# A change to a kernel

A Trainium2 kernel in raw Bass. Each change is traced through the code before it is run; then its result is given, and at the end why.

## The inputs

The reference program's inputs, by name, type and shape:

~~~text
x: float32 [128, 32, 512]
itok_B_78_3631: int32 [128]
itok_B_0_15: int32 [128]
itok_B_2_6: int32 [128]
L0_cond_log_dt: float32 [32]
L0_cond_C: float32 [32, 64, 2]
L0_cond_log_A_real: float32 [32, 64]
L0_cond_A_imag: float32 [32, 64]
L0_cond_D: float32 [32]
L1_cond_weights: float32 [16, 32, 32]
L2_cond_weights: float32 [16, 32, 32]
L3_cond_W_gate: float32 [1376, 512]
L3_cond_W_up: float32 [1376, 512]
L3_cond_W_down: float32 [512, 1376]
L3_cond_A_gate: float32 [1, 16, 16, 512]
L3_cond_B_gate: float32 [1, 16, 1376, 16]
L3_cond_A_up: float32 [1, 16, 16, 512]
L3_cond_B_up: float32 [1, 16, 1376, 16]
L3_cond_A_down: float32 [1, 16, 16, 1376]
L3_cond_B_down: float32 [1, 16, 512, 16]
~~~

## The kernel

This version passes the check below. Parts that the changes do not touch are left out, as marked.

~~~python
import math
from contextlib import ExitStack
import concourse.bass as bass
from concourse import mybir
ALU = mybir.AluOpType
ACT = mybir.ActivationFunctionType
F32 = mybir.dt.float32
F32R = mybir.dt.float32r
I32 = mybir.dt.int32
SP, ACTE = mybir.EngineType.SP, mybir.EngineType.Activation
B, C, T = 128, 32, 512
NS = 64
NCOND = 16
F = 1376
NA, RANK = 16, 16
P = 128
KT = T // P
FT = -(-F // P)
FTAIL = F - (FT - 1) * P
FP = FT * P
UI, UN = 32, T // 32
GB = P // C
NG = 2
BB = NG * GB
TB = BB * C
NBLK = B // BB
WGU = 2 * KT * FP
TN = GB * C
NT = B // GB
PAIRS = ((8, 11), (0, 4), (4, 8))
FW = {q: min(b * P, F) - a * P for q, (a, b) in enumerate(PAIRS)}
NAG = 2 * GB * RANK
KW = 2 * F + NAG
OFF_U = F + NAG
NAD = GB * RANK
DW = NAD + T + NAD
DH = (NAD + T) // 2
WA, WAD, WB, WBD = RANK * 2 * KT, RANK * FT, FT * 2 * P, T
WDJ = ((0, 4), (4, 8), (8, 11))
NW = 2 * KT + len(WDJ)
ROUND = 12582912.0
PIC = 3.1415925
# ... lines 43 to 46 left out
K_ID, K_BLK = 0, 128
K_N = 384
K_T, K_PU, K_PV, K_S = 0, 512, 528, 560
K_PN = 568
UCOLS, VCOLS = C * UN, C * UI
X_SB = UCOLS
X_SBH = UCOLS + C
X_COS = UCOLS + 2 * C
X_CB = X_COS + UCOLS
X_V = X_CB + C
X_N = X_V + VCOLS
def cond_resid_kernel(nc, xT, x, lens, idx, ssm, dskip, cst, cstp, w1t, w2, wall, ta, tad, tb, tbd, out):
    kpad = nc.dram_tensor("kpad", (C, P + T), F32, kind="Internal").ap()
    x1p = nc.dram_tensor("x1p", (B * C, T), F32, kind="Internal").ap()
    tm_d = nc.dram_tensor("tm_d", (NCOND, C, 2, C), F32, kind="Internal").ap()
    x1p_bct = x1p.rearrange("(b c) t -> b c t", c=C)
    ctx = ExitStack()
    with ctx:
        def sem(name):
            return ctx.enter_context(nc.semaphore(name))
        def sbin(stack):
            return lambda name, shape, dt=F32: stack.enter_context(nc.sbuf_tensor(name, shape, dt))
        ps = ctx.enter_context(nc.psum_tensor("ps", [P, 8, 512], F32))
# ... lines 70 to 76 left out
        def split_buffers(name, shape):
            hi = sbin(ctx)(name + "_hi", shape, F32R)
            with ExitStack() as raw_only:
                raw = sbin(raw_only)(name + "_raw", shape)
            return hi, raw, sbin(ctx)(name + "_lo", shape, F32R)
        sb = sbin(ctx)
        cs = sb("cs", [P, 2 * P])
        ixs = sb("ixs", [1, 2 * B], I32)
        leni = sb("leni", [P, 1], I32)
        lenf = sb("lenf", [P, 1])
        odd = sb("odd", [P, 1])
        mask4 = sb("mask4", [P, GB])
        wbd = sb("wbd", [P, 2, 2, P], F32R)
# ... lines 90 to 93 left out
        sb = sbin(prep)
# ... lines 95 to 103 left out
        kf = sb("kf", [UN, C, UI])
        wms = sb("wms", [C, NCOND, 2, C])
        w1s = sb("w1s", [C, NCOND, C])
        w2s = sb("w2s", [C, NCOND, C])
        prep.close()
        sb = sbin(conv)
        us = [sb("us_hi", [P, 4, KT * B], F32R), sb("us_lo", [P, 4, KT * B], F32R)]
        ts_ = [sb("ts_hi", [P, 4, T], F32R), sb("ts_lo", [P, 4, T], F32R)]
        yo = sb("yo", [P, 4, T])
        tr = sb("tr", [P, 4, T])
        ur = sb("ur", [P, 4, KT * B])
        mk = sb("mk", [P, T])
        conv.close()
        sb = sbin(ctx)
        mask = sb("mask", [P, GB * RANK])
        braw = sb("braw", [P, 4 * 2 * P])
        bst = sb("bst", [P, 2, 4 * 2 * P], F32R)
        bdraw = sb("bdraw", [P, T])
        bdst = sb("bdst", [P, T], F32R)
        agraw = sb("agraw", [P, GB * WA])
        adraw = sb("adraw", [P, GB * WAD])
        x1_hi, xa, x1_lo = split_buffers("x1", [P, T])
        x1s = [x1_hi, x1_lo]
        xb = sb("xb", [P, T])
        x3n = sb("x3n", [P, 2, T])
        x3s = [sb("x3_hi", [P, KT, TN], F32R), sb("x3_lo", [P, KT, TN], F32R)]
        act_t = sb("act_t", [P, T])
        ats = [sb("at_hi", [P, T], F32R), sb("at_lo", [P, T], F32R)]
        tm = sb("tm", [P, 2, P])
        ts2 = [sb("t_hi", [P, 2, P], F32R), sb("t_lo", [P, 2, P], F32R)]
        tdm = sb("tdm", [P, P])
        tds = [sb("td_hi", [P, P], F32R), sb("td_lo", [P, P], F32R)]
        outb = sb("outb", [P, T])
        names = """pk cst cstp small lens w12 zer kf kst kout wm wms tst u0 u1 tt0 tt1
            a1 da dch ph ex tg kuv kps uhi thi usp0 usp1 usp2 usp3 tsp0 tsp1 tsp2 tsp3 whi wlo wlv y0 y1 y2 y3
            ev0 ev1 ev2 ev3 yst0 yst1 done wz msk
            xin xsum x1hi x1lo wbd x3mm x3n x3t x3hi x3lo
            ag aghi aglo ad adhi adlo b bhi blo bd bdhi bdlo
            bfree la tm tmt thi2 tlo2 gu silu mul att ahi alo td tdm tdt tdhi tdlo accd evac ost""".split() + [
            f"wl{n}" for n in range(NW)]
        s = {n: sem("s_" + n) for n in names}
        def at(eng, value):
            return value if isinstance(value, int) else eng.snap(value)
        ident = cs[:, K_ID:K_ID + P]
        tvals = csp[:, K_T:K_T + T]
        def load_toeplitz(eng, h, p):
            src = kpad[bass.ds(h, 2), 0:T] if not isinstance(h, int) else kpad[h:h + 2, 0:T]
            src = bass.AP(src.tensor, src.offset, [[1, P], [P + T, 2], [1, T]])
            eng.dma_start(tr[:, 2 * p:2 * p + 2, :], src).then_inc(s[f"tt{p}"], 16)
        def entries(engine, i, which, count, lo, hi):
            row = ixs[0:1, bass.ds((i * 2 + which) * BB + lo, hi - lo)]
            _, values = nc.values_load_multi_w_load_instructions(row, engines=(engine,), min_val=0, max_val=count - 1)
            return [bass.ds(v, 1) for v in values]
        pu = csp[:, K_PU:K_PU + UN]
        pv = csp[:, K_PV:K_PV + UI]
        def outer(eng, dst, col, powers, n):
            return eng.tensor_tensor(dst.rearrange("p (h n) -> p h n", n=n),
                                     sm[:, col, :].unsqueeze(2).to_broadcast([P, C, n]),
                                     powers.unsqueeze(1).to_broadcast([P, C, n]), ALU.mult)
        def w_part(gate_up, down, n):
            if n < 2 * KT:
                u, k = n // KT, n % KT
                return gate_up[:, k, u * OFF_U:u * OFF_U + F]
            j0, j1 = WDJ[n - 2 * KT]
            return down[:, j0:j1, NAD:NAD + T]
        def w_hbm(n):
            if n < 2 * KT:
                return wall[:, n * FP:n * FP + F]
            j0, j1 = WDJ[n - 2 * KT]
            return wall[:, WGU + j0 * T:WGU + j1 * T].rearrange("p (j t) -> p j t", t=T)
        def ad_slot(tile, p):
            o = (NAD + T) * p
            return tile[:, :, o:o + NAD]
        def ag_view(tile, u):
            o = F + u * NAD
            return tile[:, :, o:o + NAD].rearrange("p k (b r) -> p k b r", r=RANK)
        def ag_from(u):
            return agraw[:].rearrange("p (b r u k) -> p u k b r", b=GB, u=2, k=KT)[:, u]
        def ad_view(tile, p):
            return ad_slot(tile, p).rearrange("p j (b r) -> p j b r", r=RANK)
        def ad_from():
            return adraw[:].rearrange("p (b r j) -> p j b r", b=GB, j=FT)
        def b_view(p, q):
            n = PAIRS[q][1] - PAIRS[q][0]
            return bst[:, (p + q) % 2, 0:n * 2 * P].rearrange("p (u j f) -> p j u f", u=2, f=P)
        def b_from(q):
            n = PAIRS[q][1] - PAIRS[q][0]
            return braw[:, 0:n * 2 * P].rearrange("p (j u f) -> p j u f", u=2, f=P)
        block = ctx.enter_context(nc.Block())
        @block.sync
        def _(sp):
            sp.dma_start(pk[:], ssm).then_inc(s["pk"], 16)
            sp.dma_start(csp[:], cstp).then_inc(s["cstp"], 16)
            sp.dma_start(cs[:], cst[:, 0:2 * P]).then_inc(s["cst"], 16)
            sp.dma_start(w1s[:], w1t).then_inc(s["w12"], 16)
            sp.dma_start(w2s[:], w2).then_inc(s["w12"], 16)
            sp.dma_start(dsk[:], dskip).then_inc(s["small"], 16)
            sp.dma_start(leni[:], lens).then_inc(s["lens"], 16)
            sp.dma_start(ixs[:], idx).then_inc(s["small"], 16)
            for p in range(2):
                sp.dma_start(ur[:, 2 * p:2 * p + 2, :], xT[2 * p:2 * p + 2].rearrange("c p w -> p c w")
                             ).then_inc(s[f"u{p}"], 16)
            for n in range(NW - 1):
# ... lines 207 to 212 left out
            def load_wbd(t, e, p):
                if t is not None:
                    sp.wait_ge(s["x3mm"], t)
                for b in range(GB):
                    p0, p1 = b * C, (b + 1) * C
                    sp.dma_start(wbd[p0:p1, p, :, p0:p1].bitcast(F32), tm_d[e[b]].rearrange("a c l d -> (a c) l d")
                                 ).then_inc(s["wbd"], 16)
            load_wbd(None, entries(SP, 0, 1, NCOND, 0, GB), 0)
            def conv_io(it, first, last):
                nxt = [at(sp, it * 4 + 4 + 2 * p) for p in range(2)]
                here = [at(sp, it * 4 + 2 * p) for p in range(2)]
                def load_u(p):
                    sp.wait_ge(s[f"usp{2 * p}"], it + 1)
                    sp.wait_ge(s[f"usp{2 * p + 1}"], it + 1)
                    sp.dma_start(ur[:, 2 * p:2 * p + 2, :],
                                 xT[bass.ds(nxt[p], 2)].rearrange("c p w -> p c w")).then_inc(s[f"u{p}"], 16)
# ... lines 229 to 231 left out
                for p in range(2):
# ... lines 233 to 239 left out
                    sp.wait_ge(s[f"ev{2 * p + 1}"], it + 1)
                    sp.dma_start(x1p_bct[:, bass.ds(here[p], 2), :], yo[:, 2 * p:2 * p + 2, :]
                                 ).then_inc(s[f"yst{p}"], 16)
            conv_io(0, True, False)
            with sp.Fori(1, C // 4 - 1) as it:
                conv_io(it, False, False)
            conv_io(C // 4 - 1, False, True)
            sp.wait_ge(s["yst0"], 16 * C // 4)
            sp.wait_ge(s["yst1"], 16 * C // 4)
            sp.wait_ge(s["done"], 3)
            def load_x(t, first=False):
                row = at(sp, t * TN)
                if not first:
                    sp.wait_ge(s["x3mm"], t)
                sp.dma_start(xa[:], x1p[bass.ds(row, TN), :]).then_inc(s["xin"], 16)
                sp.dma_start(xb[:], x[bass.ds(row, TN), :]).then_inc(s["xin"], 16)
            def load_ag(t, e, first=False):
                if not first:
                    sp.wait_ge(s["aglo"], t)
                for b in range(GB):
                    sp.dma_start(agraw[:, b * WA:(b + 1) * WA], ta[e[b]].rearrange("a p w -> (a p) w")
                                 ).then_inc(s["ag"], 16)
            def load_ad(t, e, first=False):
                if not first:
                    sp.wait_ge(s["adlo"], t)
                for b in range(GB):
                    sp.dma_start(adraw[:, b * WAD:(b + 1) * WAD], tad[e[b]].rearrange("a p w -> (a p) w")
                                 ).then_inc(s["ad"], 16)
            def load_b(t, e, q, first=False):
                if not first:
                    sp.wait_ge(s["blo"], t * 3 + q)
                    sp.sem_inc(s["bfree"], 1)
                o, w = PAIRS[q][0] * 2 * P, (PAIRS[q][1] - PAIRS[q][0]) * 2 * P
                for b in range(GB):
                    rows = tb[e[b], :, o:o + w].rearrange("a k w -> (a k) w")
                    sp.dma_start(braw[b * 2 * RANK:(b + 1) * 2 * RANK, 0:w],
                                 rows.unsqueeze(1).to_broadcast([RANK, 2, w])).then_inc(s["b"], 16)
            def load_bd(t, e, first=False):
                if not first:
                    sp.wait_ge(s["bdlo"], t)
                for b in range(GB):
                    rows = tbd[e[b]].rearrange("a k w -> (a k) w")
                    sp.dma_start(bdraw[b * 2 * RANK:(b + 1) * 2 * RANK, :],
                                 rows.unsqueeze(1).to_broadcast([RANK, 2, T])).then_inc(s["bd"], 16)
            def store_out(t):
                row = at(sp, t * TN)
                sp.wait_ge(s["evac"], t + 1)
                sp.dma_start(out[bass.ds(row, TN), :], outb[:]).then_inc(s["ost"], 16)
            def tile_io(t, p, here, there, mixes, first=False, last=False):
                load_b(t, here, 1)
                if not last:
                    load_x(t + 1)
                    load_ag(t + 1, there)
                    load_ad(t + 1, there)
                    load_wbd(t if not first else None, mixes, 1 - p)
                load_b(t, here, 2)
                if not last:
                    load_b(t + 1, there, 0)
                if not first:
                    store_out(t - 1)
                if not last:
                    load_bd(t + 1, there)
            def block_io(i, first=False, last=False):
                here = entries(SP, i, 0, NA, 0, BB)
                there = None if last else entries(SP, i + 1, 0, NA, 0, GB)
                mixes = entries(SP, i, 1, NCOND, GB, BB)
                after = None if last else entries(SP, i + 1, 1, NCOND, 0, GB)
                if first:
                    load_x(0, True)
                    load_ag(0, here[0:GB], True)
                    load_b(0, here[0:GB], 0, True)
                    load_ad(0, here[0:GB], True)
                    load_bd(0, here[0:GB], True)
                tile_io(i * 2, 0, here[0:GB], here[GB:], mixes, first=first)
                tile_io(i * 2 + 1, 1, here[GB:], there, after, last=last)
            block_io(0, first=True)
            with sp.Fori(1, NBLK - 1) as i:
                block_io(i)
            block_io(NBLK - 1, last=True)
            store_out(NT - 1)
            sp.wait_ge(s["ost"], 16 * NT)
        @block.gpsimd
        def _(pool):
            nc.gpsimd.memset(zer[:], 0.0).then_inc(s["zer"], 1)
            nc.gpsimd.memset(wbd[:].bitcast(F32), 0.0).then_inc(s["wz"], 1)
            pool.wait_ge(s["da"], 1)
            pool.wait_ge(s["cstp"], 16)
            outer(nc.gpsimd, ex[:, 0:UCOLS], 2, pu, UN)
            outer(nc.gpsimd, ex[:, UCOLS:], 2, pv, UI).then_inc(s["ex"], 1)
            pool.wait_ge(s["w12"], 32)
            pool.wait_ge(s["cst"], 16)
            idc = cs[0:C, K_ID:K_ID + C].unsqueeze(1).to_broadcast([C, NCOND, C])
            nc.gpsimd.tensor_tensor(w1s[:], w1s[:], idc, ALU.add).then_inc(s["kst"], 1)
            nc.gpsimd.tensor_tensor(w2s[:], w2s[:], idc, ALU.add).then_inc(s["kst"], 1)
            def w_low(n):
                pool.wait_ge(s["whi"], n + 1)
                nc.gpsimd.tensor_tensor(w_part(wg_lo, wd_lo, n), w_part(wg_raw, wd_raw, n),
                                        w_part(wg_hi, wd_hi, n).bitcast(F32), ALU.subtract).then_inc(s["wlo"], 1)
            w_low(0)
            pool.wait_ge(s["tg"], 1)
# ... lines 340 to 342 left out
            def lows(it):
                for k in range(4):
                    pool.wait_ge(s["thi"], it * 4 + k + 1)
                    nc.gpsimd.tensor_tensor(ts_[1][:, k, :], tr[:, k, :], ts_[0][:, k, :].bitcast(F32),
                                            ALU.subtract).then_inc(s[f"tsp{k}"], 1)
            with pool.Fori(0, C // 4) as it:
                lows(it)
# ... lines 350 to 354 left out
            pool.wait_ge(s["done"], 3)
            sub = nc.gpsimd.tensor_tensor
            def x_sum(t):
                pool.wait_ge(s["xin"], (t + 1) * 32)
                sub(xa[:], xa[:], xb[:], ALU.add).then_inc(s["xsum"], 1)
            def x1_low(t):
                pool.wait_ge(s["x1hi"], t + 1)
                sub(x1_lo[:], xa[:], x1_hi[:].bitcast(F32), ALU.subtract).then_inc(s["x1lo"], 1)
            def ag_low(t):
                pool.wait_ge(s["aghi"], t + 1)
                for u in range(2):
                    last = sub(ag_view(wg_lo, u), ag_from(u), ag_view(wg_hi, u).bitcast(F32), ALU.subtract)
                last.then_inc(s["aglo"], 1)
            def ad_low(t, p):
                pool.wait_ge(s["adhi"], t + 1)
                sub(ad_view(wd_lo, p), ad_from(), ad_view(wd_hi, p).bitcast(F32), ALU.subtract).then_inc(s["adlo"], 1)
            def b_low(t, p, q):
                pool.wait_ge(s["bhi"], t * 3 + q + 1)
                v = b_view(p, q)
                sub(v, b_from(q), v.bitcast(F32), ALU.subtract).then_inc(s["blo"], 1)
            def bd_low(t):
                pool.wait_ge(s["bdhi"], t + 1)
                sub(bdst[:], bdraw[:], bdst[:].bitcast(F32), ALU.subtract).then_inc(s["bdlo"], 1)
            x_sum(0)
            x1_low(0)
            ag_low(0)
            w_low(9)
            w_low(10)
            b_low(0, 0, 0)
            ad_low(0, 0)
            def tile_lows(t, p, last=False):
                if not last:
                    x_sum(t + 1)
                b_low(t, p, 1)
                if not last:
                    ag_low(t + 1)
                    x1_low(t + 1)
                b_low(t, p, 2)
                if not last:
                    ad_low(t + 1, 1 - p)
                bd_low(t)
                if not last:
                    b_low(t + 1, 1 - p, 0)
            with pool.Fori(0, NBLK - 1) as i:
                tile_lows(i * 2, 0)
                tile_lows(i * 2 + 1, 1)
            tile_lows(NT - 2, 0)
            tile_lows(NT - 1, 1, last=True)
        @block.scalar
        def _(act):
            def w_high(chunks):
                for n in chunks:
                    act.wait_ge(s[f"wl{n}"], 16)
                    nc.scalar.activation(w_part(wg_hi, wd_hi, n), w_part(wg_raw, wd_raw, n), ACT.Copy
                                         ).then_inc(s["whi"], 1)
            act.wait_ge(s["zer"], 1)
            act.dma_start(kpad[:, 0:P - 1], zer[:, 0:P - 1]).then_inc(s["kout"], 16)
            act.wait_ge(s["ex"], 1)
            nc.scalar.activation(sm[:, 4, :], sm[:, 2, :], ACT.Tanh, scale=0.5).then_inc(s["a1"], 1)
            nc.scalar.activation(ex[:], ex[:], ACT.Exp).then_inc(s["a1"], 1)
            w_high((0,))
            act.wait_ge(s["ph"], 1)
            for lo, hi, off in ((0, X_COS, None), (X_COS, X_V, K_S + 4), (X_V, X_N, K_S + 3)):
                last = nc.scalar.activation(xs[:, lo:hi], xs[:, lo:hi], ACT.Sin,
                                            **({} if off is None else {"bias": csp[:, off:off + 1]}))
            last.then_inc(s["tg"], 1)
            act.wait_ge(s["wm"], 1)
            wm3 = wmp.rearrange("c (s d) -> c s d", d=C)
            nc.scalar.activation(wms[:, :, 0, :].bitcast(F32R), wm3, ACT.Copy).then_inc(s["wms"], 1)
            w_high(range(1, NW - 1))
            act.wait_ge(s["kf"], 1)
            act.dma_start(kpad[:, P - 1:P - 1 + T].rearrange("h (i j) -> i h j", j=UI), kf[:]).then_inc(s["kout"], 16)
            for k in range(4):
                act.wait_ge(s[f"u{k // 2}"], 16)
                nc.scalar.activation(us[0][:, k, :], ur[:, k, :], ACT.Copy).then_inc(s["uhi"], 1)
            act.wait_ge(s["kout"], 32)
            act.wait_ge(s["tst"], 16)
# ... lines 432 to 434 left out
            def highs(it, first):
                for k in range(4):
                    if not first:
                        act.wait_ge(s[f"u{k // 2}"], it * 16 + 16)
                        act.wait_ge(s[f"y{k}"], it)
                        nc.scalar.activation(us[0][:, k, :], ur[:, k, :], ACT.Copy).then_inc(s["uhi"], 1)
                    act.wait_ge(s[f"tt{k // 2}"], it * 16 + 16)
                    nc.scalar.activation(ts_[0][:, k, :], tr[:, k, :], ACT.Copy).then_inc(s["thi"], 1)
            highs(0, True)
            w_high((NW - 1,))
            with act.Fori(1, C // 4) as it:
                highs(it, False)
            for k in range(4):
                act.wait_ge(s[f"y{k}"], C // 4)
            act.sem_inc(s["done"], 1)
            act.wait_ge(s["done"], 3)
            copy = nc.scalar.activation
            def x1_high(t):
                act.wait_ge(s["xsum"], t + 1)
                copy(x1_hi[:], xa[:], ACT.Copy).then_inc(s["x1hi"], 1)
            def x3_copy(t, p):
                act.wait_ge(s["x3mm"], t + 1)
                copy(x3n[:, p, :], misc, ACT.Copy).then_inc(s["x3n"], 1)
            def x3_high(t):
                act.wait_ge(s["x3t"], t + 1)
                copy(x3s[0][:].rearrange("p k n -> p (k n)"), misc, ACT.Copy).then_inc(s["x3hi"], 1)
            def ag_high(t, first=False):
                act.wait_ge(s["ag"], (t + 1) * 16 * GB)
                if not first:
                    act.wait_ge(s["la"], t)
                for u in range(2):
                    last = copy(ag_view(wg_hi, u), ag_from(u), ACT.Copy)
                last.then_inc(s["aghi"], 1)
            def ad_high(t, p, free=None):
                act.wait_ge(s["ad"], (t + 1) * 16 * GB)
                if free is not None:
                    act.wait_ge(s["td"], free)
                copy(ad_view(wd_hi, p), ad_from(), ACT.Copy).then_inc(s["adhi"], 1)
            def b_high(t, p, q, free=None):
                act.wait_ge(s["b"], (t * 3 + q + 1) * 16 * GB)
                if free is not None:
                    act.wait_ge(s["gu"], free)
                copy(b_view(p, q), b_from(q), ACT.Copy, scale=odd[:, 0:1]).then_inc(s["bhi"], 1)
            def bd_high(t, first=False):
                act.wait_ge(s["bd"], (t + 1) * 16 * GB)
                if not first:
                    act.wait_ge(s["accd"], t)
                copy(bdst[:], bdraw[:], ACT.Copy, scale=odd[:, 0:1]).then_inc(s["bdhi"], 1)
            def silu(t, p, q):
                w = FW[q]
                act.wait_ge(s["gu"], t * 3 + q + 1)
                copy(act_t[:, 0:w], gub[2 * ((p + q) % 2)][:, 0:w], ACT.Silu).then_inc(s["silu"], 1)
            def a_high(t, q):
                n = PAIRS[q][1] - PAIRS[q][0]
                act.wait_ge(s["att"], t * 3 + q + 1)
                copy(ats[0][:, 0:n * P], atp[:, 0:n * P], ACT.Copy).then_inc(s["ahi"], 1)
            def t_high(t):
                act.wait_ge(s["tmt"], t + 1)
                copy(ts2[0][:].rearrange("p u n -> p (u n)"), misc[:, 0:2 * P], ACT.Copy).then_inc(s["thi2"], 1)
            def td_high(t):
                act.wait_ge(s["tdt"], t + 1)
                copy(tds[0][:], misc[:, 0:P], ACT.Copy).then_inc(s["tdhi"], 1)
            x1_high(0)
            ag_high(0, True)
            x3_copy(0, 0)
            act.wait_ge(s["msk"], 1)
            b_high(0, 0, 0)
            x3_high(0)
            ad_high(0, 0)
            def tile_act(t, p, first=False, last=False):
                if not first:
                    silu(t - 1, 1 - p, 2)
                    a_high(t - 1, 2)
                t_high(t)
                b_high(t, p, 1, None if first else t * 3)
                if not last:
                    ag_high(t + 1)
                    x1_high(t + 1)
                silu(t, p, 0)
                if not first:
                    td_high(t - 1)
                a_high(t, 0)
                b_high(t, p, 2, t * 3 + 1)
                if not last:
                    ad_high(t + 1, 1 - p, None if first else t)
                bd_high(t, first)
                silu(t, p, 1)
                a_high(t, 1)
                if not last:
                    b_high(t + 1, 1 - p, 0, t * 3 + 2)
                    x3_copy(t + 1, 1 - p)
                    x3_high(t + 1)
            tile_act(0, 0, first=True)
            tile_act(1, 1)
            with act.Fori(1, NBLK - 1) as i:
                tile_act(i * 2, 0)
                tile_act(i * 2 + 1, 1)
            tile_act(NT - 2, 0)
            tile_act(NT - 1, 1, last=True)
            silu(NT - 1, 1, 2)
            a_high(NT - 1, 2)
            td_high(NT - 1)
        @block.vector
        def _(dve):
            chain = [0]
            def link(ins):
                chain[0] += 1
                ins.then_inc(s["dch"], 1)
                dve.wait_ge(s["dch"], chain[0])
            V = nc.vector
            def w_low(n):
                dve.wait_ge(s["whi"], n + 1)
                V.tensor_tensor(w_part(wg_lo, wd_lo, n), w_part(wg_raw, wd_raw, n),
                                w_part(wg_hi, wd_hi, n).bitcast(F32), ALU.subtract).then_inc(s["wlv"], 1)
            def v(n):
                return sm[:, n, :]
            DT, EA, A_, BI, TH = 0, 1, 2, 3, 4
            aim, cr, ci = pk[:, 2, :], pk[:, 3, :], pk[:, 4, :]
# ... lines 553 to 555 left out
            link(V.tensor_scalar(ek, e0, 1.0 / math.log(2.0), ROUND, ALU.mult, ALU.add))
            link(V.tensor_scalar(ek, ek, -ROUND, None, ALU.add))
            link(V.scalar_tensor_tensor(out=er, in0=ek, scalar=-L1, in1=e0, op0=ALU.mult, op1=ALU.add))
            V.tensor_scalar(two_k[:], ek, 127.0, 2.0 ** 23, ALU.add, ALU.mult)
            link(V.scalar_tensor_tensor(out=er, in0=ek, scalar=-L2, in1=er, op0=ALU.mult, op1=ALU.add))
            link(V.tensor_scalar(eq, er, 1.0 / 5040.0, None, ALU.mult))
            for n in range(6, 0, -1):
                link(V.scalar_tensor_tensor(out=eq, in0=eq, scalar=1.0 / math.factorial(n), in1=er, op0=ALU.add,
# ... lines 564 to 574 left out
            V.tensor_copy(xs[:, X_CB:X_CB + C], v(BI))
            link(V.tensor_scalar(xs[:, X_SBH:X_SBH + C], v(BI), 0.5, None, ALU.mult))
            i2p = 1.0 / (2.0 * math.pi)
            col = [csp[:, K_S + n:K_S + n + 1] for n in range(8)]
# ... lines 579 to 590 left out
            link(V.tensor_copy(lenf[:], leni[:]))
            link(V.tensor_scalar(mk[:], tvals, lenf[:, 0:1], None, ALU.is_lt))
            dve.wait_ge(s["a1"], 2)
            OM, RC, EM, A2, I2, ER, EI, GR, GI, TR_, TI = 5, 6, 7, 8, 9, 10, 11, 12, 13, 14, 15
            T1, T2, PP, QQ, XA, XB = 16, 17, 18, 19, 20, 22
            def pair(n):
                return sm[:, n:n + 2, :]
            def twice(a):
                return a.unsqueeze(1).to_broadcast([P, 2, C])
# ... lines 600 to 636 left out
            V.tensor_tensor(wms[:, :, 1, :].bitcast(F32R), wmp.rearrange("c (s d) -> c s d", d=C),
                            wms[:, :, 0, :], ALU.subtract).then_inc(s["wms"], 1)
            for n in range(2):
                dve.wait_ge(s["kps"], n + 1)
# ... lines 641 to 647 left out
            def evac(it, first):
                def u_low(k):
                    dve.wait_ge(s["uhi"], it * 4 + k + 1)
                    V.tensor_tensor(us[1][:, k, :], ur[:, k, :], us[0][:, k, :].bitcast(F32),
                                    ALU.subtract).then_inc(s[f"usp{k}"], 1)
                def out_of_psum(k):
                    dve.wait_ge(s[f"y{k}"], it + 1)
                    if not first:
                        dve.wait_ge(s[f"yst{k // 2}"], it * 16)
                    V.tensor_tensor(yo[:, k, :], yp[k], mk[:], ALU.mult).then_inc(s[f"ev{k}"], 1)
# ... lines 658 to 683 left out
            V.tensor_scalar(mask[:].rearrange("p (b r) -> p b r", b=GB), mask4[:].unsqueeze(2).to_broadcast([P, GB, RANK]),
                            0.5, None, ALU.mult).then_inc(s["msk"], 1)
            dve.wait_ge(s["msk"], 1)
            tt = V.tensor_tensor
            def x3_low(t):
                dve.wait_ge(s["x3hi"], t + 1)
                tt(x3s[1][:].rearrange("p k n -> p (k n)"), misc, x3s[0][:].rearrange("p k n -> p (k n)").bitcast(F32),
                   ALU.subtract).then_inc(s["x3lo"], 1)
            def t_mask(t, p):
                dve.wait_ge(s["la"], t + 1)
                dup = [2, NAD, 2]
                tt(tm[:].rearrange("p u (n e) -> p u n e", e=2),
                   gub[2 * (p % 2)][:, FW[0]:FW[0] + NAG].rearrange("p (u n) -> p u n", u=2).unsqueeze(3).to_broadcast([P] + dup),
                   mask[:].unsqueeze(1).unsqueeze(3).to_broadcast([P] + dup), ALU.mult).then_inc(s["tm"], 1)
            def t_low(t):
                dve.wait_ge(s["thi2"], t + 1)
                tt(ts2[1][:].rearrange("p u n -> p (u n)"), misc[:, 0:2 * P],
                   ts2[0][:].rearrange("p u n -> p (u n)").bitcast(F32), ALU.subtract).then_inc(s["tlo2"], 1)
            def act_mul(t, p, q):
                w = FW[q]
                dve.wait_ge(s["silu"], t * 3 + q + 1)
                tt(act_t[:, 0:w], act_t[:, 0:w], gub[2 * ((p + q) % 2) + 1][:, 0:w], ALU.mult).then_inc(s["mul"], 1)
            def a_low(t, q):
                n = PAIRS[q][1] - PAIRS[q][0]
                dve.wait_ge(s["ahi"], t * 3 + q + 1)
                tt(ats[1][:, 0:n * P], atp[:, 0:n * P], ats[0][:, 0:n * P].bitcast(F32), ALU.subtract
                   ).then_inc(s["alo"], 1)
            def td_mask(t, p):
                dve.wait_ge(s["td"], t + 1)
                cols = acc[0][:, 0:NAD] if p == 0 else acc[1][:, DH - NAD:DH]
                dup = [NAD, 2]
                tt(tdm[:].rearrange("p (n e) -> p n e", e=2), cols.unsqueeze(2).to_broadcast([P] + dup),
                   mask[:].unsqueeze(2).to_broadcast([P] + dup), ALU.mult).then_inc(s["tdm"], 1)
            def td_low(t):
                dve.wait_ge(s["tdhi"], t + 1)
                tt(tds[1][:], misc[:, 0:P], tds[0][:].bitcast(F32), ALU.subtract).then_inc(s["tdlo"], 1)
            def out_sum(t, p, stored=None):
                dve.wait_ge(s["accd"], t + 1)
                if stored is not None:
                    dve.wait_ge(s["ost"], stored)
                cut = DH - NAD if p == 0 else DH
                left = acc[0][:, NAD:DH] if p == 0 else acc[0]
                right = acc[1] if p == 0 else acc[1][:, 0:DH - NAD]
                tt(outb[:, 0:cut], left, x3n[:, p, 0:cut], ALU.add)
                tt(outb[:, cut:T], right, x3n[:, p, cut:T], ALU.add).then_inc(s["evac"], 1)
            x3_low(0)
            def tile_dve(t, p, first=False, second=False, last=False):
                if not first:
                    act_mul(t - 1, 1 - p, 2)
# ... lines 733 to 761 left out
        def _(pe):
# ... lines 763 to 774 left out
            PASSES = ((0, 0), (0, 1), (1, 0))
            def conv_block(it, first):
                for k in range(4):
                    pe.wait_ge(s[f"usp{k}"], it + 1)
                    pe.wait_ge(s[f"tsp{k}"], it + 1)
                    if not first:
                        pe.wait_ge(s[f"ev{k}"], it)
                    for c in range(KT):
                        for a, b in PASSES:
                            last = mm(yp[k][:, c * P:T], us[a][:, k, c * P:(c + 1) * P], ts_[b][:, k, 0:T - c * P],
                                      start=(c == 0 and a + b == 0), stop=(c == KT - 1 and a == 1))
                    last.then_inc(s[f"y{k}"], 1)
# ... lines 787 to 791 left out
            def mix(t, p):
                pe.wait_ge(s["x1lo"], t + 1)
                pe.wait_ge(s["wbd"], (t + 1) * 16 * GB)
                for n, (a, b) in enumerate(PASSES):
                    last = mm(misc, wbd[:, p, a, :], x1s[b][:], start=(n == 0), stop=(n == 2))
                last.then_inc(s["x3mm"], 1)
            def x3_turn(t, p):
                pe.wait_ge(s["x3n"], t + 1)
                for k in range(KT):
                    last = nc.tensor.transpose(misc[:, k * P:(k + 1) * P], x3n[:, p, k * P:(k + 1) * P], ident)
                last.then_inc(s["x3t"], 1)
            def chunk(p, q, u):
                bank = gub[2 * ((p + q) % 2) + u]
                w = FW[q]
                o = u * OFF_U + PAIRS[q][0] * P
                n = w + NAG if (q == 0 and u == 0) else w
                for k in range(KT):
                    for a, b in PASSES:
                        last = mm(bank[:, 0:n], x3s[a][:, k, :], wgs[b][:, k, o:o + n],
                                  start=(k == 0 and a + b == 0), stop=False, skip_group_check=True)
                return last
            def lora_b(t, p, q):
                pe.wait_ge(s["blo"], t * 3 + q + 1)
                w = FW[q]
                n = (PAIRS[q][1] - PAIRS[q][0]) * P
                for u in range(2):
                    for a in range(2):
                        last = mm(gub[2 * ((p + q) % 2) + u][:, 0:w], ts2[a][:, u, :],
                                  bst[:, (p + q) % 2, u * n:u * n + w], start=False, stop=(a == 1),
                                  skip_group_check=True)
                last.then_inc(s["gu"], 1)
            def t_turn(t):
                pe.wait_ge(s["tm"], t + 1)
                for u in range(2):
                    last = nc.tensor.transpose(misc[:, u * P:(u + 1) * P], tm[:, u, :], ident)
                last.then_inc(s["tmt"], 1)
            def td_turn(t):
                pe.wait_ge(s["tdm"], t + 1)
                nc.tensor.transpose(misc[:, 0:P], tdm[:], ident).then_inc(s["tdt"], 1)
            def a_turn(t, q):
                pe.wait_ge(s["mul"], t * 3 + q + 1)
                j0, j1 = PAIRS[q]
                for j in range(j0, j1):
                    m = P if j < FT - 1 else FTAIL
                    o = (j - j0) * P
                    last = nc.tensor.transpose(atp[0:m, o:o + P], act_t[:, o:o + m], ident)
                last.then_inc(s["att"], 1)
            def down(t, p, q):
                pe.wait_ge(s["alo"], t * 3 + q + 1)
                j0, j1 = PAIRS[q]
                for j in range(j0, j1):
                    m = P if j < FT - 1 else FTAIL
                    for a, b in PASSES:
                        for h in range(2):
                            o = NAD * p + h * DH
                            last = mm(acc[h], ats[a][0:m, (j - j0) * P:(j - j0 + 1) * P], wds[b][0:m, j, o:o + DH],
                                      start=(q == 0 and j == j0 and a + b == 0), stop=False, skip_group_check=True)
                if q == 2:
                    last.then_inc(s["td"], 1)
            def lora_b_down(t, p):
                pe.wait_ge(s["tdlo"], t + 1)
                pe.wait_ge(s["bdlo"], t + 1)
                cut = DH - NAD if p == 0 else DH
                left = acc[0][:, NAD:DH] if p == 0 else acc[0]
                right = acc[1] if p == 0 else acc[1][:, 0:DH - NAD]
                for a in range(2):
                    mm(left, tds[a][:], bdst[:, 0:cut], start=False, stop=(a == 1), skip_group_check=True)
                    last = mm(right, tds[a][:], bdst[:, cut:T], start=False, stop=(a == 1), skip_group_check=True)
                last.then_inc(s["accd"], 1)
            mix(0, 0)
# ... lines 862 to 864 left out
            def tile_pe(t, p, first=False, last=False):
                pe.wait_ge(s["x3lo"], t + 1)
                pe.wait_ge(s["aglo"], t + 1)
                chunk(p, 0, 0).then_inc(s["la"], 1)
                if not first:
                    a_turn(t - 1, 2)
                chunk(p, 0, 1)
                t_turn(t)
                if not first:
                    down(t - 1, 1 - p, 2)
                pe.wait_ge(s["tlo2"], t + 1)
                lora_b(t, p, 0)
                chunk(p, 1, 0)
                if not first:
                    td_turn(t - 1)
                a_turn(t, 0)
                chunk(p, 1, 1)
                if not first:
                    lora_b_down(t - 1, 1 - p)
                lora_b(t, p, 1)
                if not first:
                    pe.wait_ge(s["evac"], t)
                else:
                    pe.wait_ge(s["wlo"], 8)
                    pe.wait_ge(s["wlv"], 3)
                pe.wait_ge(s["adlo"], t + 1)
                down(t, p, 0)
                chunk(p, 2, 0)
                a_turn(t, 1)
                if not last:
                    mix(t + 1, 1 - p)
                chunk(p, 2, 1)
                lora_b(t, p, 2)
                if not last:
                    x3_turn(t + 1, 1 - p)
                down(t, p, 1)
            tile_pe(0, 0, first=True)
            tile_pe(1, 1)
            with pe.Fori(1, NBLK - 1) as i:
                tile_pe(i * 2, 0)
                tile_pe(i * 2 + 1, 1)
            tile_pe(NT - 2, 0)
            tile_pe(NT - 1, 1, last=True)
            a_turn(NT - 1, 2)
            down(NT - 1, 1, 2)
            td_turn(NT - 1)
            lora_b_down(NT - 1, 1)
def kernel(**inputs):
# ... lines 913 to 919 left out
    def twice(a):
        return np.concatenate([a.T, a.T], axis=0)
    ssm = np.stack([np.broadcast_to(g["L0_cond_log_dt"], (P, C)), twice(g["L0_cond_log_A_real"]),
                    twice(g["L0_cond_A_imag"]), twice(g["L0_cond_C"][..., 0]), twice(g["L0_cond_C"][..., 1])], axis=1)
    cst = np.zeros((P, K_N), np.float32)
    cst[:, K_ID:K_ID + P] = np.eye(P)
    cst[:, K_BLK:K_BLK + TB] = 0.5 * np.kron(np.eye(BB), np.ones((RANK, C)))
    cstp = np.zeros((P, K_PN), np.float32)
    cstp[:, K_T:K_T + T] = np.arange(T)
# ... lines 929 to 937 left out
    def hidden(w):
        o = np.zeros((P, KT, FP), np.float32)
        o[:, :, :F] = w.T.reshape(KT, P, F).transpose(1, 0, 2)
        return o.reshape(P, KT * FP)
    wd = np.zeros((FP, T), np.float32)
    wd[:F] = g["L3_cond_W_down"].T
    wall = np.concatenate([hidden(g["L3_cond_W_gate"]), hidden(g["L3_cond_W_up"]),
                           wd.reshape(FT, P, T).transpose(1, 0, 2).reshape(P, FT * T)], axis=1)
    a2 = np.stack([g["L3_cond_A_gate"][0], g["L3_cond_A_up"][0]], axis=1)
    ta = a2.reshape(NA, 2, RANK, KT, P).transpose(0, 4, 2, 1, 3).reshape(NA, P, WA)
    ad = np.zeros((NA, RANK, FP), np.float32)
    ad[:, :, :F] = g["L3_cond_A_down"][0]
    tad = ad.reshape(NA, RANK, FT, P).transpose(0, 3, 1, 2).reshape(NA, P, WAD)
    b2 = np.zeros((NA, RANK, 2, FP), np.float32)
    b2[:, :, 0, :F] = g["L3_cond_B_gate"][0].transpose(0, 2, 1)
    b2[:, :, 1, :F] = g["L3_cond_B_up"][0].transpose(0, 2, 1)
    tb = b2.reshape(NA, RANK, 2, FT, P).transpose(0, 1, 3, 2, 4).reshape(NA, RANK, WB)
    tbd = g["L3_cond_B_down"][0].transpose(0, 2, 1)
    arrays = {
# ... lines 957 to 962 left out
    }
    nc = bacc.Bacc("TRN2", target_bir_lowering=False, num_devices=1)
    feeds, args = {}, []
    for name, a in arrays.items():
        a = np.ascontiguousarray(a)
        feeds["in_" + name] = a
        args.append(nc.dram_tensor("in_" + name, a.shape, mb.dt.from_np(a.dtype), kind="ExternalInput").ap())
    args.append(nc.dram_tensor("out_x", (B * C, T), mb.dt.from_np(np.dtype("float32")), kind="ExternalOutput").ap())
# ... lines 971 to 974 left out
~~~

## The check

Each version is built for the chip and then run in the instruction-level simulator with its race detector on. The run must end, and the outputs must be finite and agree with the reference within bounds. A version can fail by a data race, a semaphore race, a deadlock, NaN or inf, wrong values, a read of memory that it has not written, or a refusal by the build. The simulator fills memory that was never written with NaN and refuses most reads of bytes that still belong to an earlier tile.

## Change 1, to the kernel above

~~~diff
--- before.py
+++ after.py
@@ -116,7 +116,7 @@
         conv.close()
         sb = sbin(ctx)
         mask = sb("mask", [P, GB * RANK])
-        braw = sb("braw", [P, 4 * 2 * P])
+        braw = sb("braw", [P, 2, 4 * 2 * P])
         bst = sb("bst", [P, 2, 4 * 2 * P], F32R)
         bdraw = sb("bdraw", [P, T])
         bdst = sb("bdst", [P, T], F32R)
@@ -138,7 +138,7 @@
             a1 da dch ph ex tg kuv kps uhi thi usp0 usp1 usp2 usp3 tsp0 tsp1 tsp2 tsp3 whi wlo wlv y0 y1 y2 y3
             ev0 ev1 ev2 ev3 yst0 yst1 done wz msk
             xin xsum x1hi x1lo wbd x3mm x3n x3t x3hi x3lo
-            ag aghi aglo ad adhi adlo b bhi blo bd bdhi bdlo
+            ag aghi aglo ad adhi adlo b0 b1 bhi blo bd bdhi bdlo
             bfree la tm tmt thi2 tlo2 gu silu mul att ahi alo td tdm tdt tdhi tdlo accd evac ost""".split() + [
             f"wl{n}" for n in range(NW)]
         s = {n: sem("s_" + n) for n in names}
@@ -186,9 +186,9 @@
         def b_view(p, q):
             n = PAIRS[q][1] - PAIRS[q][0]
             return bst[:, (p + q) % 2, 0:n * 2 * P].rearrange("p (u j f) -> p j u f", u=2, f=P)
-        def b_from(q):
+        def b_from(p, q):
             n = PAIRS[q][1] - PAIRS[q][0]
-            return braw[:, 0:n * 2 * P].rearrange("p (j u f) -> p j u f", u=2, f=P)
+            return braw[:, (p + q) % 2, 0:n * 2 * P].rearrange("p (j u f) -> p j u f", u=2, f=P)
         block = ctx.enter_context(nc.Block())
         @block.sync
         def _(sp):
@@ -265,15 +265,15 @@
                 for b in range(GB):
                     sp.dma_start(adraw[:, b * WAD:(b + 1) * WAD], tad[e[b]].rearrange("a p w -> (a p) w")
                                  ).then_inc(s["ad"], 16)
-            def load_b(t, e, q, first=False):
-                if not first:
-                    sp.wait_ge(s["blo"], t * 3 + q)
+            def load_b(t, e, p, q, free=None):
+                if free is not None:
+                    sp.wait_ge(s["blo"], free)
                     sp.sem_inc(s["bfree"], 1)
                 o, w = PAIRS[q][0] * 2 * P, (PAIRS[q][1] - PAIRS[q][0]) * 2 * P
                 for b in range(GB):
                     rows = tb[e[b], :, o:o + w].rearrange("a k w -> (a k) w")
-                    sp.dma_start(braw[b * 2 * RANK:(b + 1) * 2 * RANK, 0:w],
-                                 rows.unsqueeze(1).to_broadcast([RANK, 2, w])).then_inc(s["b"], 16)
+                    sp.dma_start(braw[b * 2 * RANK:(b + 1) * 2 * RANK, (p + q) % 2, 0:w],
+                                 rows.unsqueeze(1).to_broadcast([RANK, 2, w])).then_inc(s[f"b{(p + q) % 2}"], 16)
             def load_bd(t, e, first=False):
                 if not first:
                     sp.wait_ge(s["bdlo"], t)
@@ -286,18 +286,18 @@
                 sp.wait_ge(s["evac"], t + 1)
                 sp.dma_start(out[bass.ds(row, TN), :], outb[:]).then_inc(s["ost"], 16)
             def tile_io(t, p, here, there, mixes, first=False, last=False):
-                load_b(t, here, 1)
                 if not last:
                     load_x(t + 1)
                     load_ag(t + 1, there)
+                load_b(t, here, p, 2, t * 3 + 1)
+                if not last:
+                    load_wbd(t if not first else None, mixes, 1 - p)
+                if not first:
+                    store_out(t - 1)
+                if not last:
+                    load_b(t + 1, there, 1 - p, 0, t * 3 + 2)
                     load_ad(t + 1, there)
-                    load_wbd(t if not first else None, mixes, 1 - p)
-                load_b(t, here, 2)
-                if not last:
-                    load_b(t + 1, there, 0)
-                if not first:
-                    store_out(t - 1)
-                if not last:
+                    load_b(t + 1, there, 1 - p, 1, t * 3 + 3)
                     load_bd(t + 1, there)
             def block_io(i, first=False, last=False):
                 here = entries(SP, i, 0, NA, 0, BB)
@@ -307,8 +307,9 @@
                 if first:
                     load_x(0, True)
                     load_ag(0, here[0:GB], True)
-                    load_b(0, here[0:GB], 0, True)
+                    load_b(0, here[0:GB], 0, 0)
                     load_ad(0, here[0:GB], True)
+                    load_b(0, here[0:GB], 0, 1)
                     load_bd(0, here[0:GB], True)
                 tile_io(i * 2, 0, here[0:GB], here[GB:], mixes, first=first)
                 tile_io(i * 2 + 1, 1, here[GB:], there, after, last=last)
@@ -371,7 +372,7 @@
             def b_low(t, p, q):
                 pool.wait_ge(s["bhi"], t * 3 + q + 1)
                 v = b_view(p, q)
-                sub(v, b_from(q), v.bitcast(F32), ALU.subtract).then_inc(s["blo"], 1)
+                sub(v, b_from(p, q), v.bitcast(F32), ALU.subtract).then_inc(s["blo"], 1)
             def bd_low(t):
                 pool.wait_ge(s["bdhi"], t + 1)
                 sub(bdst[:], bdraw[:], bdst[:].bitcast(F32), ALU.subtract).then_inc(s["bdlo"], 1)
@@ -392,9 +393,8 @@
                 b_low(t, p, 2)
                 if not last:
                     ad_low(t + 1, 1 - p)
+                    b_low(t + 1, 1 - p, 0)
                 bd_low(t)
-                if not last:
-                    b_low(t + 1, 1 - p, 0)
             with pool.Fori(0, NBLK - 1) as i:
                 tile_lows(i * 2, 0)
                 tile_lows(i * 2 + 1, 1)
@@ -471,10 +471,11 @@
                     act.wait_ge(s["td"], free)
                 copy(ad_view(wd_hi, p), ad_from(), ACT.Copy).then_inc(s["adhi"], 1)
             def b_high(t, p, q, free=None):
-                act.wait_ge(s["b"], (t * 3 + q + 1) * 16 * GB)
+                slot = (p + q) % 2
+                act.wait_ge(s[f"b{slot}"], (t * 3 + q - slot) * 8 * GB + 16 * GB)
                 if free is not None:
                     act.wait_ge(s["gu"], free)
-                copy(b_view(p, q), b_from(q), ACT.Copy, scale=odd[:, 0:1]).then_inc(s["bhi"], 1)
+                copy(b_view(p, q), b_from(p, q), ACT.Copy, scale=odd[:, 0:1]).then_inc(s["bhi"], 1)
             def bd_high(t, first=False):
                 act.wait_ge(s["bd"], (t + 1) * 16 * GB)
                 if not first:
@@ -507,22 +508,23 @@
                     a_high(t - 1, 2)
                 t_high(t)
                 b_high(t, p, 1, None if first else t * 3)
+                silu(t, p, 0)
+                if not first:
+                    td_high(t - 1)
+                a_high(t, 0)
                 if not last:
                     ag_high(t + 1)
                     x1_high(t + 1)
-                silu(t, p, 0)
-                if not first:
-                    td_high(t - 1)
-                a_high(t, 0)
                 b_high(t, p, 2, t * 3 + 1)
+                silu(t, p, 1)
                 if not last:
                     ad_high(t + 1, 1 - p, None if first else t)
+                a_high(t, 1)
+                if not last:
+                    x3_copy(t + 1, 1 - p)
+                    b_high(t + 1, 1 - p, 0, t * 3 + 2)
                 bd_high(t, first)
-                silu(t, p, 1)
-                a_high(t, 1)
-                if not last:
-                    b_high(t + 1, 1 - p, 0, t * 3 + 2)
-                    x3_copy(t + 1, 1 - p)
+                if not last:
                     x3_high(t + 1)
             tile_act(0, 0, first=True)
             tile_act(1, 1)
@@ -882,6 +884,7 @@
                 if not first:
                     lora_b_down(t - 1, 1 - p)
                 lora_b(t, p, 1)
+                chunk(p, 2, 0)
                 if not first:
                     pe.wait_ge(s["evac"], t)
                 else:
@@ -889,7 +892,6 @@
                     pe.wait_ge(s["wlv"], 3)
                 pe.wait_ge(s["adlo"], t + 1)
                 down(t, p, 0)
-                chunk(p, 2, 0)
                 a_turn(t, 1)
                 if not last:
                     mix(t + 1, 1 - p)
~~~

### Trace

1. Hunks in order.
- `braw` grows to `[P, 2, 1024]`. Semaphore `b` becomes `b0`, `b1`. `b_from` takes `p` and picks slot `(p + q) % 2`.
- `load_b` takes `p` and `free`, writes slot `(p + q) % 2`, and increments that slot's semaphore.
- `tile_io` is reordered: `load_b(t+1, ..., 0)` and `(…, 1)` are issued in tile t, and `load_ad` comes after `store_out`. The first block preloads q=0 and q=1.
- Pool: `b_low(t+1, 0)` moves before `bd_low(t)`.
- Activation engine: `b_high` waits on the slot semaphore. `ag_high`, `x1_high`, `ad_high`, `bd_high`, `x3_copy` and `b_high(t+1, 0)` move.
- PE: `chunk(p, 2, 0)` moves ahead of the `evac`/`wlo`/`wlv`/`adlo` waits and of `down(t, p, 0)`.

2. Space. After `conv.close()` the late buffers stack on the same base as the conv buffers. Conv set: us 16384, ts 16384, yo 8192, tr 8192, ur 8192, mk 2048, total 59392 bytes. Late set: mask 256, braw 8192, bst 8192, bdraw+bdst 4096, agraw 2048, adraw 2816, x1_hi and xa/x1_lo 4096, xb 2048, x3n 4096, x3s 4096, act_t 2048, ats 4096, tm 1024, ts2 2048, tdm 512, tds 1024, outb 2048, total 52736. The late set stays below the conv set, so the peak does not move. Semaphores go from 105 named here to 106, against the 256 on the core, of which some are reserved.

3. Everything behind `braw` shifts by 4096 bytes over the dead conv buffers. Can a late write hit `yo` (32768 to 40960) while its store still reads it? That range now holds parts of x3n, x3s and act_t. Their first writes follow `x3mm`, which needs `x1lo`, `xsum` and `xin`, and SP issues `load_x(0)` only after both `yst` waits and `done` 3. Slot 1 of `braw` (4352 to 8448) lies over us_hi and the first 256 bytes of us_lo. SP writes it after `done`, and the activation engine adds its increment only after every `y{k}` reaches 8, when PE has read both. The other increments of `done` are in lines left out. The order holds as far as printed.

4. Slot arithmetic. With n = 3t+q and p = t%2, the slot is n%2. Load n must follow `b_low` n-2, that is `blo >= n-1`. Printed: n=3t+2 uses `t * 3 + 1`, n=3t+3 uses `t * 3 + 2`, n=3t+4 uses `t * 3 + 3`. Trip t=0: n=2 waits 1, n=3 waits 2, n=4 waits 3, while n=0 and n=1 wait for none into unused slots. Middle t=15: n=47 waits 46. Last t=31: only n=95, waiting 94; n=93 and n=94 came from t=30. Pool runs `b_low` in n order after its move, so counts name the right pieces. `b_low` n waits on `bhi`, so the high copy's read is covered too.

5. Slot semaphore. Each load posts 4×16 = 64. The wait is `(t * 3 + q - slot) * 8 * GB + 16 * GB` = (n-slot)·32+64. n=0: 64 on b0; n=1: 64 on b1; n=2: 128 on b0; n=95: 94·32+64 = 3072 = 48·64 on b1. Could the next load on the semaphore fill the count early? Load n+2 is issued only after `blo >= n+1`, which follows `b_high` n's wait. The Trainium skill's DMA page warns of just that sharing, and here one load per semaphore is in flight. The four DMAs of a load are waited for in full. Subtraction on loop expressions occurs already in `store_out(t - 1)`.

6. `bst` reuse. `b_high` n must follow `gu >= n-1`: n=3t+1 waits 3t, n=3t+2 waits 3t+1, n=3t+3 waits 3t+2. All match; n=0 and n=1 need none. Operand shapes after the integer index equal the earlier ones: `[32, w]` for the DMA, four dimensions for the copies.

7. Moved `chunk(p, 2, 0)`. It writes `gub[2*(p%2)]` with start at its first product, the bank of q=0. Are its readers done? `t_mask` reads it before `t_turn(t)` passes `tm`; silu(t,0) precedes `mul`, and `a_turn(t, 0)` waited `mul >= 3t+1`. Both precede the new place. silu(t,1) and its multiply read the other pair of banks, so no bank is shared.

8. Does it read weights before `wlo` 8 and `wlv` 3 on tile 0? It reads columns 1024 to 1376 of gate parts 0 to 3. Those parts are written by whole-part instructions that `chunk(0, 0, 0)` already consumed across columns 0 to 512. Their gate (lines 862-864) is left out, but it must precede that earlier read. `w_low(9)` and `(10)` concern `wd` only, and `down(0, 0, 0)` still sits behind the waits. The ag columns begin at 1376, outside the read, so `ag_high(t+1)`, waiting `la >= t+1`, cannot touch them.

9. Does PE lose an order that x3n relied on? `x3_copy(t+1)` overwrites x3n[1-p], read by out_sum(t-1). It waits `x3mm >= t+2`, from `mix(t+1)`, still after PE's `evac >= t`. `x3_high(t+1)` waits for `x3_turn(t+1)`, after every chunk of tile t. The Trainium skill's TensorE page has matmuls complete in program order, so x3s is free.

10. Cycle over `ad`. `ad_high(t+1)` now stands between silu(t,1) and `a_high(t, 1)`, while `load_ad(t+1)` stands behind `store_out(t-1)`, which needs `evac >= t`. Does that need the stalled engine? out_sum(t-1) needs `accd` t, from `lora_b_down(t-1)`, which needs td_high(t-1) (earlier) and `bdlo >= t` (previous tile). The vector order is left out, yet PE needs `evac >= t` before `a_turn(t, 1)`, so out_sum cannot wait behind a_low(t,1). If it follows act_mul(t,1), silu(t,1) is already issued. `load_b(t+1, 0)` needs `b_low(t, 1)`, whose copy is earlier. `td >= t` comes from `down(t-1, 2)`. No cycle.

11. Cycle over `bd`. SP ends tile t at `bdlo >= t+1`, holding back tile t+1's loads. `bd_high(t)` now follows `x3_copy(t+1)` and `b_high(t+1, 0)`. The first needs x, wbd and x1 of t+1, all loaded earlier in SP's tile t; `x1_high(t+1)` precedes it. `down(t, 0)` needs `adlo >= t+1`, made in tile t-1. The second needs `load_b(t+1, 0)`, earlier on SP, and `gu >= 3t+2`, from `lora_b(t, 1)`. Pool reaches `bd_low(t)` after `ad_low(t+1)` and `b_low(t+1, 0)`, both fed. Nothing needs tile t+1's SP work.

12. Tile start: `b_high(t, 1)` needs a load at the end of SP tile t-1, behind `blo >= 3t`, made by `b_low(t-1, 2)`. `b_high(t, 2)` needs `blo >= 3t+1`, made by `b_low(t, 0)` in Pool's tile t-1. On t=0 those are the preload and the prologue's `b_low(0, 0, 0)`. The last tile's waits use nothing beyond n=95, and `bd(31)` was loaded in t=30.

13. Weighing: slots, counts, banks and cycles close. The riskiest new access is the early load into `braw`, closed by `sp.wait_ge(s["blo"], free)`; next is the early `chunk(p, 2, 0)`, closed by `pe.wait_ge(s["mul"], t * 3 + q + 1)`. The remaining doubt lies in the vector order left out. The forecast is a pass.

Verdict before the run: it passes the check (chance of passing: 88 in 100).

### Result

The version passed the check. It also gave the right result on a Trainium2 chip.

## Why change 1 passed

A near version failed with a semaphore race:

~~~text
SemaphoreRace: Activation (I-1974) waits for semaphore $167 s_b >= 64, which can be met by SP (I-432) (incremented it to 16), SP (I-439) (incremented it to 32), SP (I-446) (incremented it to 48), SP (I-453) (incremented it to 64) and also by SP (I-453) (incremented it to 64), SP (I-476) (incremented it to 80), SP (I-479) (incremented it to 96), SP (I-482) (incremented it to 112): on hardware the wait may pass after either.
~~~

From that version to this one:

~~~diff
--- before.py
+++ after.py
@@ -139,5 +139,5 @@
             ev0 ev1 ev2 ev3 yst0 yst1 done wz msk
             xin xsum x1hi x1lo wbd x3mm x3n x3t x3hi x3lo
-            ag aghi aglo ad adhi adlo b bhi blo bd bdhi bdlo
+            ag aghi aglo ad adhi adlo b0 b1 bhi blo bd bdhi bdlo
             bfree la tm tmt thi2 tlo2 gu silu mul att ahi alo td tdm tdt tdhi tdlo accd evac ost""".split() + [
             f"wl{n}" for n in range(NW)]
@@ -274,5 +274,5 @@
                     rows = tb[e[b], :, o:o + w].rearrange("a k w -> (a k) w")
                     sp.dma_start(braw[b * 2 * RANK:(b + 1) * 2 * RANK, (p + q) % 2, 0:w],
-                                 rows.unsqueeze(1).to_broadcast([RANK, 2, w])).then_inc(s["b"], 16)
+                                 rows.unsqueeze(1).to_broadcast([RANK, 2, w])).then_inc(s[f"b{(p + q) % 2}"], 16)
             def load_bd(t, e, first=False):
                 if not first:
@@ -472,5 +472,6 @@
                 copy(ad_view(wd_hi, p), ad_from(), ACT.Copy).then_inc(s["adhi"], 1)
             def b_high(t, p, q, free=None):
-                act.wait_ge(s["b"], (t * 3 + q + 1) * 16 * GB)
+                slot = (p + q) % 2
+                act.wait_ge(s[f"b{slot}"], (t * 3 + q - slot) * 8 * GB + 16 * GB)
                 if free is not None:
                     act.wait_ge(s["gu"], free)
~~~

The easiest place to break was the count on the staging loads. `braw` now has two slots, and `block_io` starts `load_b(0, here[0:GB], 0, 0)` and `load_b(0, here[0:GB], 0, 1)` with no wait between them. `.then_inc(s[f"b{(p + q) % 2}"], 16)` keeps the counts apart. Loads n=0 and n=1 count on `b0` and `b1`, and `b_high` waits for 64 on its own slot's semaphore. Load n+2 reuses that semaphore only after `blo` reaches n+1, so `b_high` n has already passed its wait.

The near version had the two slots but one `b`. Its message shows `s_b >= 64` met by one set of SP increments (to 16, 32, 48, 64), or by a set that runs on to 80, 96 and 112. Those are likely the four DMAs of the first load and the early DMAs of the second. DMA completions are not ordered, so increments of the second load could stand in for a missing one of the first, and `b_high` would read rows not yet landed.

The message says that on hardware the wait may pass after either set, and the DMA skill page gives the rule that prevents it: one semaphore per in-flight slot. The original kernel shared `b` safely because `sp.wait_ge(s["blo"], t * 3 + q)` stood before every later load.

The trace in hindsight. The forecast was right. Step 5 decided it, with the slot counts of step 4.

Step 2 is false: "from 105 named here to 106"; the list gives 93 names plus 11 `wl`, so 104 becomes 105.

Step 8 is false: "It reads columns 1024 to 1376" and "across columns 0 to 512". `PAIRS[2]` is (4, 8), so `chunk(p, 2, 0)` reads columns 512 to 1024. `PAIRS[0]` is (8, 11), so `chunk(0, 0, 0)` reads 1024 to 1504. The whole-part argument still holds.

Steps 3, 8 and 10 leaned partly on left-out lines: the other `done` increments, the gate before tile 0, the vector order. The pass settles their doubts for the simulator; the right result on the chip agrees but does not prove the order there.

To carry over. When a DMA staging buffer gains a second slot so that two loads are in flight, check that each slot has its own semaphore. Check too that the next load on that semaphore is issued only after the earlier load's waiter has passed, or after all of the earlier load's increments have landed.
